# A change to a kernel

A Trainium2 kernel in Tile for eight cores. Each change is traced through the code before it is run; then its result is given, and at the end why.

## The inputs

From the reference program:

~~~python
kernel_name = 'mk_early_fusion_d1_tok_img1024_r4_52950c'
~~~

The reference program's inputs, by name, type and shape, before any split over the cores:

~~~text
x: bfloat16 [128, 3, 64, 64]
txt: bfloat16 [128, 32, 256]
L0_tok_W: bfloat16 [256, 768]
L0_tok_b: bfloat16 [256]
L0_tok_pos_emb: bfloat16 [16, 256]
L0_attn_W_qkv: bfloat16 [256, 768]
L0_attn_b_qkv: bfloat16 [768]
L0_attn_W_out: bfloat16 [256, 256]
L0_attn_b_out: bfloat16 [256]
L0_ffn_weight: bfloat16 [256, 256]
L0_ffn_ln_gamma: bfloat16 [256]
L0_ffn_ln_beta: bfloat16 [256]
~~~

## The kernel

This version passes the check below.

~~~python
import ml_dtypes
import numpy as np
from concourse import mybir
import concourse.bass as bass
from concourse.libnrt import PhysicalAddress
from concourse.kernels.custom_comms.operand import get_peer_info
ACT = mybir.ActivationFunctionType
ALU = mybir.AluOpType
AX = mybir.AxisListType
F32 = mybir.dt.float32
BF = mybir.dt.bfloat16
SCALE = 512.0 ** -0.5
MAGIC = 12582912.0
MASK_NEG = -1e30
SAFE = 1e30
CLIP = float(np.float32(128.0 - 1e-5)) / 128.0
EARLY = 40
def input_shard_spec():
    b = ("core_a", "core_b", "hbm")
    return {"x": (b, None, None, None), "txt": (b, None, None)}
def _core(me, logical):
    for pnc in range(8):
        c = PhysicalAddress(me.node_id, me.rid, pnc)
        if c.to_logical() == logical:
            return c
    raise AssertionError((me, logical))
C_ID, C_E, C_BO, C_E0, C_S, C_MA, C_MB, C_MK, C_SL, C_END = 0, 128, 256, 384, 512, 640, 768, 832, 840, 1224
def _consts():
    c = np.zeros((128, C_END), np.float32)
    p = np.arange(128)
    c[:, C_ID:C_ID + 128] = np.eye(128)
    for r in range(4):
        for a in range(2):
            for b in range(2):
                for d in range(16):
                    c[32 * r + 16 * a + d, C_E + (a * 2 + b) * 32 + 16 * b + d] = 1.0
    c[:, C_BO:C_BO + 128] = p[:, None] // 16 == p[None, :] // 16
    for k in range(16):
        c[k, C_MA + p[p % 16 == k]] = 1.0
    c[0, C_E0:C_E0 + 128] = 1.0
    c[32, C_E0:C_E0 + 128] = 1.0
    c[p % 16, C_S + p] = 1.0
    c[16, C_S:C_S + 128] = 1.0
    for q in range(64):
        c[(p < 16) & (p > q % 16), C_MB + q] = MASK_NEG
    for g in range(8):
        c[p // 16 == g, C_MK + g] = 1.0
    for j in range(3):
        for n in range(j, 16, 3):
            for g in range(8):
                c[g * 16 + n, C_SL + j * 128 + g * 16 + n // 3] = 1.0
    c = np.ascontiguousarray(c.astype(ml_dtypes.bfloat16)).view(np.float32)
    return c
def kernel(tc, ins, outs):
    nc = tc.nc
    out = outs[0]
    x, txt = ins["x"], ins["txt"]
    with tc.sbuf_pool(name="sb", bufs=1) as sb, tc.psum_pool(name="ps", bufs=1) as pp, tc.manual_schedule():
        def T(shape, dt, name):
            return sb.tile(shape, dt, name=name)
        ring = [0]
        def PS():
            ring[0] += 1
            if ring[0] % 8 in (2, 5, 7) and ring[0] < EARLY:
                return PJ()
            if ring[0] % 8 in (0, 4) and ring[0] < EARLY:
                return PF()
            return pp.tile([128, 512], F32, name="ps", tag="ps", bufs=3)
        def PJ():
            return pp.tile([128, 512], F32, name="pj", tag="pj", bufs=3)
        def PF():
            return pp.tile([128, 512], F32, name="pf", tag="pf", bufs=2)
        vcopy, acopy = nc.vector.tensor_copy, nc.scalar.copy
        txl = T([128, 2, 2, 256], BF, "txl")
        hi = T([128, 2, 256], BF, "hi")
        hbo = T([128, 2, 3, 256], BF, "hbo")
        xs = T([96, 2, 1024], BF, "xs")
        Wt = T([128, 2, 768], BF, "Wt")
        Wq = T([128, 2, 768], BF, "Wq")
        Wo = T([128, 2, 256], BF, "Wo")
        Wf = T([128, 2, 256], BF, "Wf")
        posb = T([128, 256], BF, "posb")
        bqr = T([128, 768], BF, "bqr")
        bor = T([128, 256], BF, "bor")
        lnr = T([128, 2, 2], BF, "lnr")
        cst = T([128, C_END], BF, "cst")
        mk = T([128, 8], F32, "mk")
        BDK = T([128, 96, 8, 16], BF, "BDK")
        BDV = T([128, 48, 8, 16, 2], BF, "BDV")
        every = {(hf, t): T([128, 8, 256], BF, f"every{hf}{t}") for hf in range(2) for t in range(3)}
        fo = {(hf, t): T([128, 256], BF, f"fo{hf}{t}") for hf in range(2) for t in range(3)}
        eps = T([128, 2], F32, "eps")
        ones = T([128, 128], F32, "ones")
        warm = T([128, 512], BF, "warm")
        xl = T([128, 6, 256], BF, "xl")
        xlT = T([128, 2, 768], BF, "xlT")
        st = T([128, 6, 6], F32, "st")
        mv = T([128, 6, 2], F32, "mv")
        rs = T([128, 6], F32, "rs")
        xr = T([96, 2, 4, 16, 16], BF, "xr")
        WR = T([128, 3, 3, 256], BF, "WR")
        xT = T([128, 3, 2, 2, 128], BF, "xT")
        WT = T([128, 6, 256], BF, "WT")
        bqc = T([128, 6], F32, "bqc")
        F = [T([128, 2, 8, 2, 48], BF, f"F{t}") for t in range(3)]
        Qc = T([128, 96, 16], BF, "Qc")
        Kc = T([128, 96, 16], BF, "Kc")
        Vc = T([128, 48, 16, 2], BF, "Vc")
        wf32 = T([128, 512], F32, "wf32")
        ws = T([128, 4], F32, "ws")
        beta = T([128, 4], F32, "beta")
        wq = T([128, 2, 256], BF, "wq")
        lng = T([128, 2, 2], F32, "lng")
        P = T([128, 32, 96], BF, "P")
        On = T([128, 96, 16], BF, "On")
        rc = T([128, 4, 384], F32, "rc")
        OT = T([128, 2, 2, 3, 128], BF, "OT")
        z = T([128, 2, 3, 256], BF, "z")
        xn = T([128, 2, 3, 2, 128], BF, "xn")
        st2 = T([128, 6, 6], F32, "st2")
        mv2 = T([128, 6, 2], F32, "mv2")
        rs2 = T([128, 6], F32, "rs2")
        offs = (0, 48, 80)
        cd = nc.inline_tensor(_consts())
        xsrc = x.rearrange("b c (p s r) w -> (b c p) s (r w)", p=2, s=2)
        sy = nc.sync.dma_start
        nc.scalar.dma_start(out=xs[:, 1, :], in_=xsrc[:, 1, :])
        sy(out=xs[:, 0, :], in_=xsrc[:, 0, :])
        sy(out=cst[:, 0:C_E], in_=cd[:, 0:C_E // 2].bitcast(BF))
        nc.scalar.dma_start(out=Wt[:], in_=ins["L0_tok_W"].rearrange("(h o) k -> o h k", h=2))
        sy(out=txl[:], in_=txt.rearrange("(h g) (q i) f -> (g q) h (i f)", h=2, q=16))
        sy(out=cst[:, C_E:C_SL], in_=cd[:, C_E // 2:C_SL // 2].bitcast(BF))
        nc.scalar.preload_act_table_set("natural_log_exp_and_others")
        nc.vector.memset(warm[:].bitcast(F32), 0.0)
        nc.vector.memset(posb[:], 0.0)
        nc.vector.memset(bqr[:], 0.0)
        sy(out=posb[0:16, :], in_=ins["L0_tok_pos_emb"][:, :])
        sy(out=posb[16:17, :], in_=ins["L0_tok_b"].rearrange("(a f) -> a f", a=1))
        sy(out=Wq[:], in_=ins["L0_attn_W_qkv"].rearrange("(h o) k -> o h k", h=2))
        sy(out=bqr[0:1, :], in_=ins["L0_attn_b_qkv"].rearrange("(a f) -> a f", a=1))
        nc.vector.memset(bor[:], 0.0)
        nc.vector.memset(eps[:, 0:1], 1e-5)
        nc.vector.memset(eps[:, 1:2], 1e-8)
        nc.vector.memset(ones[:], 1.0)
        nc.vector.memset(hbo[:].rearrange("p a b c -> p (a b c)").bitcast(F32), 0.0)
        nc.gpsimd.memset(BDV[:].rearrange("p a b c d -> p (a b c d)").bitcast(F32), 0.0)
        sy(out=Wf[:], in_=ins["L0_ffn_weight"].rearrange("(h o) k -> o h k", h=2))
        sy(out=Wo[:], in_=ins["L0_attn_W_out"].rearrange("(h o) k -> o h k", h=2))
        sy(out=cst[:, C_SL:C_END], in_=cd[:, C_SL // 2:C_END // 2].bitcast(BF))
        sy(out=bor[0:1, :], in_=ins["L0_attn_b_out"].rearrange("(a f) -> a f", a=1))
        sy(out=lnr[:, 0, :], in_=ins["L0_ffn_ln_gamma"].rearrange("(h p) -> p h", h=2))
        sy(out=lnr[:, 1, :], in_=ins["L0_ffn_ln_beta"].rearrange("(h p) -> p h", h=2))
        tv = txt.rearrange("(a g) n f -> g a n f", a=2)
        sy(out=hbo[5::16, :, 1:3, :].rearrange("p a j f -> p a (j f)"), in_=tv[:, :, 0:2, :].rearrange("g a n f -> g a (n f)"))
        for g in range(8):
            sy(out=hbo[16 * g + 6:16 * g + 16].rearrange("p a j f -> p a (j f)"), in_=tv[g, :, 2:32, :].rearrange("a (o j) f -> o a (j f)", j=3))
        ident = cst[:, C_ID:C_ID + 128]
        E = cst[:, C_E:C_E + 128].rearrange("p (k m) -> p k m", k=4)
        E0 = cst[:, C_E0:C_E0 + 128]
        def heat(n):
            pwm = PS()
            for k in range(n):
                nc.tensor.matmul(pwm[:], lhsT=warm[:, 0:128], rhs=warm[:], start=True, stop=True)
        def stats(t, src, st, mv):
            nc.vector.bn_stats(out=st[:, t, :], in_=src)
            nc.vector.bn_aggr(out=mv[:, t, :], in_=st[:, t, :])
        def rstd(sl, mv, rs, mul, k):
            nc.scalar.activation(rs[:, sl], mv[:, sl, 1], ACT.Ln, bias=eps[:, k:k + 1], scale=mul)
            nc.scalar.activation(rs[:, sl], rs[:, sl], ACT.Exp, scale=-0.5)
        heat(7)
        for s in range(2):
            vcopy(xr[:, s], xs[:, s, :].rearrange("p (r v w) -> p v r w", v=4, w=16))
        for phh in range(2):
            px = PS()
            pxb = px[:].bitcast(BF)
            for k in range(8):
                src = xr[:, k // 4, k % 4, phh * 8:(phh + 1) * 8, :].rearrange("p a b -> p (a b)")
                nc.tensor.transpose(pxb[:, k * 96:(k + 1) * 96], src, ident[0:96, 0:96])
            for c in range(3):
                src = pxb[:, 0:768].rearrange("p (k b c n) -> p c b n k", k=8, b=16, c=3)[:, c]
                dst = xT[:, c, phh].rearrange("p i m -> p (i m)").rearrange("p (b n k) -> p b n k", b=16, n=2)
                (vcopy if phh else acopy)(dst, src)
        for kp in range(2):
            pw = PS()
            pwb = pw[:].bitcast(BF)
            for kt in range(3):
                for oh in range(2):
                    nc.tensor.transpose(pwb[:, kt * 256 + oh * 128:kt * 256 + oh * 128 + 128], Wt[:, oh, (kp * 3 + kt) * 128:(kp * 3 + kt + 1) * 128], ident)
            (vcopy if kp else acopy)(WT[:, kp * 3:kp * 3 + 3, :].rearrange("p a b -> p (a b)"), pwb[:, 0:768])
        heat(2)
        def bns(t, src):
            nc.vector.bn_stats(out=st[:, t, :], in_=src)
        def agg(t):
            nc.vector.bn_aggr(out=mv[:, t, :], in_=st[:, t, :])
        nm = T([128, 6], F32, "nm")
        nc.gpsimd.tensor_copy(mk[:], cst[:, C_MK:C_MK + 8])
        for part in range(2):
            for u in (0, 1, 2):
                src = bqr[:] if u == 2 else Wq[:, u, :]
                if part == 0:
                    nc.gpsimd.tensor_copy(WR[:, u, 0:2, :].rearrange("p t (c d) -> p t c d", c=16), src.rearrange("p (c t d) -> p t c d", t=3, d=16)[:, 0:2])
                else:
                    nc.gpsimd.tensor_copy(WR[:, u, 2, :].rearrange("p (d c) -> p d c", d=16), src.rearrange("p (c t d) -> p t d c", t=3, d=16)[:, 2])
        def bias_cols():
            pb = PS()
            for ten in range(3):
                for h in range(2):
                    nc.tensor.matmul(pb[:, ten * 2 + h:ten * 2 + h + 1], lhsT=WR[:, 2, ten, h * 128:(h + 1) * 128], rhs=ident[:, 0:1], start=True, stop=True)
            vcopy(bqc[:], pb[:, 0:6])
        def rows(t):
            return txl[:, t % 2, t // 2 - 1, :]
        pe = [PS(), PS()]
        for i in range(2):
            o = pe[i][:, 0:256]
            for c in range(3):
                for phh in range(2):
                    nc.tensor.matmul(o, lhsT=xT[:, c, phh, i, :], rhs=WT[:, 2 * c + phh, :], start=(c == 0 and phh == 0), stop=False)
            nc.tensor.matmul(o, lhsT=cst[:, C_S:C_S + 128], rhs=posb[:], start=False, stop=True)
        heat(4)
        def nmean(sl):
            nc.vector.scalar_tensor_tensor(nm[:, sl], mv[:, sl, 0], -1.0, rs[:, sl], ALU.mult, ALU.mult)
        def a_norm(t, src):
            nc.scalar.activation(xl[:, t, :], src, ACT.Identity, bias=nm[:, t:t + 1], scale=rs[:, t:t + 1])
        def v_norm(t, src):
            nc.vector.tensor_scalar(xl[:, t, :], src, mv[:, t, 0:1], rs[:, t:t + 1], ALU.subtract, ALU.mult)
        bns(2, rows(2))
        bns(3, rows(3))
        agg(2)
        agg(3)
        rstd(slice(2, 4), mv, rs, 1.0, 0)
        bns(4, rows(4))
        bns(5, rows(5))
        agg(4)
        agg(5)
        nmean(slice(2, 4))
        bns(0, pe[0][:, 0:256])
        bns(1, pe[1][:, 0:256])
        agg(0)
        agg(1)
        a_norm(2, rows(2))
        rstd(slice(4, 6), mv, rs, 1.0, 0)
        a_norm(3, rows(3))
        rstd(slice(0, 2), mv, rs, 1.0, 0)
        v_norm(4, rows(4))
        v_norm(5, rows(5))
        nmean(slice(1, 2))
        v_norm(0, pe[0][:, 0:256])
        a_norm(1, pe[1][:, 0:256])
        pt = [PS()[:].bitcast(BF) for _ in range(2)]
        pi = [PS()[:].bitcast(BF) for _ in range(2)]
        for t in (2, 4, 3, 5, 0, 1):
            if t == 0:
                heat(2)
                bias_cols()
            for fh in range(2):
                dst = pi[fh][:, t * 128:(t + 1) * 128] if t < 2 else pt[fh][:, (t - 2) * 128:(t - 1) * 128]
                nc.tensor.transpose(dst, xl[:, t, fh * 128:(fh + 1) * 128], ident)
        for fh in range(2):
            dst = xlT[:, fh, :].rearrange("p (b n) -> p b n", b=16)[:, :, 16:48].rearrange("p b (q i) -> p b q i", i=2)
            src = pt[fh][:, 0:512].rearrange("p (i b q) -> p b q i", i=2, b=16)
            (vcopy if fh else acopy)(dst, src)
        for fh in range(2):
            dst = xlT[:, fh, :].rearrange("p (b n) -> p b n", b=16)[:, :, 0:16]
            src = pi[fh][:, 0:256].rearrange("p (b n) -> p b n", b=16)
            (vcopy if fh else acopy)(dst, src)
        for i in range(2):
            acopy(hi[:, i, :], pe[i][:, 0:256])
        def qkv(ten, h, eng):
            pair = [PS(), PS()]
            for hf in range(2):
                for fh in range(2):
                    nc.tensor.matmul(pair[hf][:, 0:384], lhsT=WR[:, fh, ten, h * 128:(h + 1) * 128], rhs=xlT[:, fh, hf * 384:(hf + 1) * 384], start=(fh == 0), stop=(fh == 1))
            return ten, h, eng, pair
        def qkv_out(ten, h, eng, pair):
            bias = bqc[:, ten * 2 + h:ten * 2 + h + 1]
            for hf in range(2):
                dst = F[ten][:, h, :, hf, :]
                src = pair[hf][:, 0:384].rearrange("p (g n) -> p g n", g=8)
                if eng[hf] == "a":
                    nc.scalar.activation(dst, src, ACT.Identity, bias=bias)
                else:
                    nc.vector.tensor_scalar(dst, src, bias, None, ALU.add)
        def shuffle(ten, engs):
            for cb in range(4):
                p = PS()
                for c_lo in range(2):
                    for g_lo in range(2):
                        lhsT = E[32 * cb:32 * cb + 32, c_lo * 2 + g_lo, :]
                        first, last = (c_lo == 0 and g_lo == 0), (c_lo == 1 and g_lo == 1)
                        for q in range(4):
                            rhs = F[ten][32 * cb:32 * cb + 32, :, 2 * q + g_lo, :, :].rearrange("p h a n -> p h (a n)")
                            o = p[32 * q:32 * q + 32, 0:384]
                            if ten == 2:
                                rhs = rhs.rearrange("p h (x y) -> p h x y", y=2)
                                o = o.rearrange("p (x h c y) -> p c h x y", h=2, c=2, y=2)[:, c_lo]
                            else:
                                o = o.rearrange("p (c h x) -> p c h x", c=2, h=2)[:, c_lo]
                            nc.tensor.matmul(o, lhsT=lhsT, rhs=rhs, start=first, stop=last, tile_position=(32 * cb, 32 * q))
                if ten == 2:
                    dst = Vc[:].rearrange("p x (h z k) y -> p z x h (k y)", h=2, z=4)[:, cb]
                    src = p[:, 0:384].rearrange("p (x h c) -> p x h c", h=2, c=4)
                else:
                    dst = (Kc if ten else Qc)[:].rearrange("p x (h z k) -> p z k h x", h=2, z=4)[:, cb]
                    src = p[:, 0:384].rearrange("p (c h x) -> p c h x", c=2, h=2)
                (acopy if engs[cb] == "a" else vcopy)(dst, src)
        def masks(x0, x1, gs):
            xh = slice(x0, x1)
            for g in gs:
                nc.vector.tensor_scalar(BDK[:, xh, g, :], Kc[:, xh, :], mk[:, g:g + 1], None, ALU.mult)
        def spread(dst, src, w):
            for g in range(8):
                r = slice(16 * g, 16 * g + 16)
                (nc.gpsimd if g in (1, 4, 6) else nc.sync).dma_start(out=dst(r, g), in_=src(r))
        nc.gpsimd.memset(BDK[:, 48:96].rearrange("p a b c -> p (a b c)").bitcast(F32), 0.0)
        wfl = Wf[:].rearrange("p a b -> p (a b)")
        wqg = T([128, 2, 256], BF, "wqg")
        bc = T([128, 2, 128], BF, "bc")
        br = T([128, 256], BF, "br")
        bh = T([128, 256], BF, "bh")
        nc.vector.memset(br[:], 0.0)
        k0 = qkv(1, 0, "av")
        k1 = qkv(1, 1, "av")
        v0 = qkv(2, 0, "aa")
        qkv_out(*k0)
        qkv_out(*k1)
        qkv_out(*v0)
        shuffle(1, "avav")
        spread(lambda r, g: BDK[r, 48:96, g, :], lambda r: Kc[r, 48:96, :], 0)
        v1 = qkv(2, 1, "aa")
        qkv_out(*v1)
        q0 = qkv(0, 0, "aa")
        masks(0, 48, range(4))
        q1 = qkv(0, 1, "av")
        qkv_out(*q0)
        qkv_out(*q1)
        shuffle(2, "avav")
        spread(lambda r, g: BDV[r, :, g].rearrange("p x c y -> p x (c y)"), lambda r: Vc[r].rearrange("p x c y -> p x (c y)"), 0)
        masks(0, 48, range(4, 8))
        shuffle(0, "aaaa")
        heat(3)
        def ffn_weights():
            nc.vector.tensor_reduce(out=ws[:, 0:1], in_=Wf[:].rearrange("p a b -> p (a b)"), axis=AX.X, op=ALU.add, apply_absolute_value=True)
            pbt = PS()
            nc.tensor.matmul(pbt[:, 0:1], lhsT=ones[:], rhs=ws[:, 0:1], start=True, stop=True)
            nc.vector.tensor_scalar(beta[:, 0:1], pbt[:, 0:1], 1.0 / 65536.0, None, ALU.mult)
            nc.vector.tensor_scalar(beta[:, 1:2], beta[:, 0:1], 1e-5, None, ALU.add)
            nc.vector.reciprocal(beta[:, 2:3], beta[:, 1:2])
            nc.vector.tensor_scalar(wf32[:], wfl, beta[:, 2:3], MAGIC, ALU.mult, ALU.add)
            nc.vector.tensor_scalar(wf32[:], wf32[:], MAGIC, 1.0, ALU.subtract, ALU.min)
            nc.vector.tensor_scalar(wq[:].rearrange("p a b -> p (a b)"), wf32[:], -1.0, None, ALU.max)
            for fh in range(2):
                nc.vector.tensor_scalar(wqg[:, fh, :], wq[:, fh, :], lng[:, 0, fh:fh + 1], None, ALU.mult)
        def ffn_bias():
            pbt = PS()
            for fh in range(2):
                nc.tensor.matmul(pbt[:, 0:256], lhsT=bc[:, fh, :], rhs=wq[:, fh, :], start=(fh == 0), stop=(fh == 1))
            vcopy(bh[:], pbt[:, 0:256])
            vcopy(br[0:1, :], bh[0:1, :])
            nc.vector.tensor_tensor(br[32:33, :], pbt[32:33, 0:256], bh[32:33, :], ALU.subtract)
        nc.gpsimd.tensor_copy(lng[:], lnr[:])
        for fh in range(2):
            nc.gpsimd.tensor_copy(bc[:, fh, :], lnr[:, 1, fh:fh + 1].to_broadcast([128, 128]))
        for e in every.values():
            nc.gpsimd.memset(e[:].rearrange("p a b -> p (a b)").bitcast(F32), 0.0)
        def VO(x):
            return BDV[:, x // 2].rearrange("p g c y -> p y (g c)")[:, x % 2]
        acc = T([128, 12], F32, "acc")
        identf = T([128, 128], F32, "identf")
        nc.gpsimd.tensor_copy(identf[:], ident)
        def raw_scores(ps, bk, last):
            for j in range(3):
                n = (3 - j) * 16
                for o4 in range(4):
                    x0 = 3 * (bk * 4 + o4) + j
                    c0 = o4 * 96 + offs[j]
                    nc.tensor.matmul(ps[:, c0:c0 + n], lhsT=BDK[:, x0].rearrange("p a b -> p (a b)"),
                                     rhs=Qc[:, x0:x0 + 3 - j, :].rearrange("p a b -> p (a b)"), start=(j == 0 and o4 == 0), stop=False)
                oo = ps[:, 0:384].rearrange("p (o k) -> p o k", o=4)[:, :, offs[j]:offs[j] + 16]
                nc.tensor.matmul(oo, lhsT=cst[:, C_MA:C_MA + 128], rhs=cst[:, C_MB:C_MB + 64].rearrange("p (o k) -> p o k", o=4), start=False, stop=(last and j == 2))
        def scores(bk):
            ps = PS()
            raw_scores(ps, bk, True)
            nc.scalar.activation(P[:, bk * 4:(bk + 1) * 4, :].rearrange("p o k -> p (o k)"), ps[:, 0:384], ACT.Exp, scale=SCALE, accum_out=acc[:, bk:bk + 1])
        def pv(pc):
            po, pn = PF(), PJ()
            Pp = P[:, pc * 8:(pc + 1) * 8, :]
            for j in range(3):
                n = (3 - j) * 16
                oo = pn[:, 0:384].rearrange("p (o k) -> p o k", o=8)[:, :, 16 * j:48]
                nc.tensor.matmul(oo, lhsT=cst[:, C_BO:C_BO + 128], rhs=Pp[:, :, offs[j]:offs[j] + n], start=(j == 0), stop=(j == 2))
            for j in range(3):
                n = (3 - j) * 16
                for o8 in range(8):
                    o = pc * 8 + o8
                    nc.tensor.matmul(po[:, o8 * 48 + 16 * j:o8 * 48 + 48], lhsT=VO(3 * o + j), rhs=P[:, o, offs[j]:offs[j] + n], start=(j == 0 and o8 == 0), stop=(j == 2 and o8 == 7))
            r = rc[:, pc]
            nc.scalar.activation(r, pn[:, 0:384], ACT.Ln)
            nc.scalar.activation(r, r, ACT.Exp, scale=-1.0, accum_out=acc[:, 8 + pc:9 + pc])
            hf = pc // 2
            tx = On[:, hf * 48:hf * 48 + 48, :].rearrange("p (j o) c -> p o j c", j=3)[:, 8 * (pc % 2):8 * (pc % 2) + 8]
            nc.vector.tensor_tensor(tx, po[:, 0:384].rearrange("p (o j c) -> p o j c", j=3, c=16), r.rearrange("p (o j c) -> p o j c", j=3, c=16), ALU.mult)
        def unshuffle(hf, engs):
            for gb in range(4):
                p = PS() if gb < 3 else PF()
                r = slice(32 * gb, 32 * gb + 32)
                for c_lo in range(2):
                    for g_lo in range(2):
                        for cb in range(4):
                            o = p[32 * cb:32 * cb + 32, 0:192].rearrange("p (h t g q) -> p g h t q", h=2, t=3, g=2)[:, g_lo]
                            s = On[r, hf * 48:hf * 48 + 48, :].rearrange("p (t q) (h z) -> p z h t q", h=2, t=3)[:, 2 * cb + c_lo]
                            first, last = (g_lo == 0 and c_lo == 0), (g_lo == 1 and c_lo == 1)
                            nc.tensor.matmul(o, lhsT=E[r, g_lo * 2 + c_lo, :], rhs=s, start=first, stop=last, tile_position=(32 * gb, 32 * cb))
                dst = OT[:, hf].rearrange("p h t (z m) -> p z (h t) m", z=4)[:, gb]
                (acopy if engs[gb] == "a" else vcopy)(dst, p[:, 0:192].rearrange("p (a m) -> p a m", m=32))
        nm2 = T([128, 6], F32, "nm2")
        zT = T([128, 2, 3, 2, 128], BF, "zT")
        proj = {}
        h2 = T([128, 2, 3, 256], BF, "h2")
        def resid(o, hf, t, last):
            nc.tensor.matmul(o, lhsT=ident, rhs=hbo[:, hf, t, :], start=True, stop=False)
            nc.tensor.matmul(o, lhsT=cst[:, C_SL + t * 128:C_SL + (t + 1) * 128], rhs=hi[:, hf, :], start=False, stop=False)
            nc.tensor.matmul(o, lhsT=E0, rhs=bor[:], start=False, stop=False)
            for h in range(2):
                nc.tensor.matmul(o, lhsT=OT[:, hf, h, t, :], rhs=Wo[:, h, :], start=False, stop=(last and h == 1))
        def project(hf, t):
            proj[hf, t] = PJ()[:, 0:256]
            resid(proj[hf, t], hf, t, True)
        def stat2(hf, t):
            k = hf * 3 + t
            sl = slice(k, k + 1)
            nc.vector.bn_stats(out=st2[:, k, :], in_=proj[hf, t])
            nc.vector.bn_aggr(out=mv2[:, k, :], in_=st2[:, k, :])
        def rnorm(hf):
            sl = slice(hf * 3, hf * 3 + 3)
            rstd(sl, mv2, rs2, 1.001, 1)
            nc.vector.scalar_tensor_tensor(nm2[:, sl], mv2[:, sl, 0], -1.0, rs2[:, sl], ALU.mult, ALU.mult)
        def norm2(hf, t, eng):
            k = hf * 3 + t
            if eng == "a":
                nc.scalar.activation(z[:, hf, t, :], proj[hf, t], ACT.Identity, bias=nm2[:, k:k + 1], scale=rs2[:, k:k + 1])
            else:
                nc.vector.tensor_scalar(z[:, hf, t, :], proj[hf, t], mv2[:, k, 0:1], rs2[:, k:k + 1], ALU.subtract, ALU.mult)
        def keep(hf, t, eng="a"):
            (acopy if eng == "a" else vcopy)(h2[:, hf, t, :], proj[hf, t])
        pend = {}
        def trans2(hf, t):
            p2 = PS()
            p2b = p2[:].bitcast(BF)
            for fh in range(2):
                nc.tensor.transpose(p2b[:, fh * 128:(fh + 1) * 128], z[:, hf, t, fh * 128:(fh + 1) * 128], ident)
            pend[hf, t] = p2b
        def zcopy(hf, t):
            acopy(zT[:, hf, t].rearrange("p a b -> p (a b)"), pend[hf, t][:, 0:256])
        def ffn(hf, t):
            o = PF()[:, 0:256]
            nc.tensor.matmul(o, lhsT=E0, rhs=br[:], start=True, stop=False)
            for fh in range(2):
                nc.tensor.matmul(o, lhsT=zT[:, hf, t, fh, :], rhs=wqg[:, fh, :], start=False, stop=(fh == 1))
            pend[hf, t] = o
        def fout(hf, t):
            o = pend[hf, t]
            nc.vector.scalar_tensor_tensor(fo[hf, t][:], o, beta[:, 0:1], h2[:, hf, t, :], ALU.mult, ALU.add)
        og = out.rearrange("(r h g) (o j) f -> h j (g o) r f", r=8, h=2, j=3)
        zmx = T([128, 2, 2, 2], F32, "zmx")
        cand = T([128, 2, 2, 2], F32, "cand")
        chk = T([128, 2], F32, "chk")
        chks = T([128, 8, 2], F32, "chks")
        nc.gpsimd.memset(chks[:], 0.0)
        top = T([1, 2], F32, "top")
        tb = T([1, 2], BF, "tb")
        fl = T([1, 2], F32, "fl")
        flag = T([1, 1], mybir.dt.int32, "flag")
        def extremes(hf):
            v = zT[:, hf].rearrange("p t f m -> p f t m")
            for k, op in enumerate((ALU.max, ALU.min)):
                nc.vector.tensor_reduce(out=zmx[:, hf, k, :], in_=v, axis=AX.XY, op=op)
        def local_max():
            for fh in range(2):
                nc.vector.tensor_scalar(cand[:, fh], zmx[:, :, :, fh], lng[:, 0, fh:fh + 1], lng[:, 1, fh:fh + 1], ALU.mult, ALU.add)
            nc.vector.tensor_reduce(out=chk[:, 0:1], in_=cand[:].rearrange("p a b c -> p (a b c)"), axis=AX.X, op=ALU.max, apply_absolute_value=True)
        def exchange(k):
            cc.remote_dma_broadcast_einops(chks[:], chk[:], remote_sem=cc.sems[k], repeat="R p f -> S p R f")
            cc.wait_inc(cc.sems[k], 16, acquire=[chks[:]])
        def global_max():
            red = T([128, 2], F32, f"red{len(pend)}")
            nc.vector.tensor_reduce(out=red[:], in_=chks[:].rearrange("p r k -> p k r"), axis=AX.X, op=ALU.max)
            pt = PS()
            for k in range(2):
                nc.tensor.transpose(pt[0:1, k * 128:(k + 1) * 128], red[:, k:k + 1], identf[:])
            nc.vector.tensor_reduce(out=top[:], in_=pt[0:1, 0:256].rearrange("p (k m) -> p k m", k=2), axis=AX.X, op=ALU.max)
        def verdict():
            nc.vector.tensor_scalar(tb[:, 0:1], top[:, 0:1], CLIP, None, ALU.mult)
            vcopy(tb[:, 1:2], top[:, 0:1])
            nc.vector.tensor_tensor(fl[:, 0:1], tb[:, 0:1], tb[:, 1:2], ALU.not_equal)
            nc.vector.tensor_scalar(fl[:, 1:2], top[:, 1:2], SAFE, None, ALU.is_le)
            nc.vector.tensor_scalar(fl[:, 1:2], fl[:, 1:2], -1.0, 1.0, ALU.mult, ALU.add)
            nc.vector.tensor_tensor(flag[:], fl[:, 0:1], fl[:, 1:2], ALU.add)
        def exact():
            g8 = T([8, 128], BF, "g8")
            pt = PS()
            nc.tensor.transpose(pt[:].bitcast(BF)[0:8, 0:128], cst[:, C_MK:C_MK + 8], ident)
            vcopy(g8[:], pt[:].bitcast(BF)[0:8, 0:128])
            sm = T([128, 384], F32, "sm")
            mt = T([128, 3, 8], F32, "mt")
            m8 = T([8, 4, 96], F32, "m8")
            nm8 = T([8, 4, 96], BF, "nm8")
            for e in every.values():
                nc.gpsimd.memset(e[:].rearrange("p a b -> p (a b)").bitcast(F32), 0.0)
            for bk in range(8):
                ps = PS()
                raw_scores(ps, bk, True)
                acopy(sm[:], ps[:, 0:384])
                back = PS()
                for i in range(3):
                    pt = PS()
                    nc.tensor.transpose(pt[:, 0:128], sm[:, i * 128:(i + 1) * 128], identf[:])
                    nc.vector.tensor_reduce(out=mt[:, i, :], in_=pt[:, 0:128].rearrange("p (g c) -> p g c", g=8), axis=AX.X, op=ALU.max)
                for i in range(3):
                    nc.tensor.transpose(back[0:8, i * 128:(i + 1) * 128], mt[:, i, :], identf[:])
                vcopy(m8[:].rearrange("p a b -> p (a b)"), back[0:8, 0:384])
                for a, b in ((16, 48), (32, 64), (32, 80)):
                    nc.vector.tensor_tensor(m8[:, :, a:a + 16], m8[:, :, a:a + 16], m8[:, :, b:b + 16], ALU.max)
                vcopy(m8[:, :, 48:64], m8[:, :, 16:32])
                vcopy(m8[:, :, 64:80], m8[:, :, 32:48])
                vcopy(m8[:, :, 80:96], m8[:, :, 32:48])
                nc.vector.tensor_scalar(nm8[:], m8[:], -1.0, None, ALU.mult)
                ps = PS()
                raw_scores(ps, bk, False)
                nc.tensor.matmul(ps[:, 0:384], lhsT=g8[:], rhs=nm8[:].rearrange("p a b -> p (a b)"), start=False, stop=True)
                nc.scalar.activation(P[:, bk * 4:(bk + 1) * 4, :].rearrange("p o k -> p (o k)"), ps[:, 0:384], ACT.Exp, scale=SCALE)
            for pc in range(4):
                pv(pc)
            for hf in range(2):
                unshuffle(hf, "avav")
                for t in range(3):
                    project(hf, t)
                    stat2(hf, t)
                    keep(hf, t)
                rnorm(hf)
                for t in range(3):
                    norm2(hf, t, "v")
                    trans2(hf, t)
                    zcopy(hf, t)
                extremes(hf)
            local_max()
            exchange(7)
            global_max()
            lim = T([128, 2], F32, "lim")
            pt = PS()
            nc.tensor.matmul(pt[:, 0:1], lhsT=ones[0:1, :], rhs=top[:, 0:1], start=True, stop=True)
            for k in range(2):
                nc.vector.tensor_scalar(lim[:, k:k + 1], pt[:, 0:1], CLIP if k == 0 else -CLIP, None, ALU.mult)
            xc = T([128, 128], F32, "xc")
            for hf in range(2):
                for t in range(3):
                    o = PF()[:, 0:256]
                    for fh in range(2):
                        nc.vector.tensor_scalar(xc[:], zT[:, hf, t, fh, :], lng[:, 0, fh:fh + 1], lng[:, 1, fh:fh + 1], ALU.mult, ALU.add)
                        nc.vector.tensor_scalar(zT[:, hf, t, fh, :], xc[:], lim[:, 0:1], lim[:, 1:2], ALU.min, ALU.max)
                    for fh in range(2):
                        nc.tensor.matmul(o, lhsT=zT[:, hf, t, fh, :], rhs=wq[:, fh, :], start=(fh == 0), stop=(fh == 1))
                    pend[hf, t] = o
                    fout(hf, t)
            for hf in range(2):
                for t in range(3):
                    cc.remote_dma_broadcast_einops(every[hf, t][:], fo[hf, t][:], remote_sem=cc.sems[8], repeat="R p f -> S p R f")
            cc.wait_inc(cc.sems[8], 96, acquire=[e[:] for e in every.values()])
            for hf in range(2):
                for t in range(3):
                    nc.sync.dma_start(out=og[hf, t], in_=every[hf, t][:])
        def send(hf, t):
            k = hf * 3 + t
            dst, src = every[hf, t], fo[hf, t]
            recv = cc.sems[k]
            for arm in tc.SwitchCoreId([mybir.EngineType.Pool, mybir.EngineType.SP], n=512):
                r = arm.logical % 8
                base = arm.logical - r
                me = arm.pa
                if r == 0:
                    if k == 0:
                        cc.wait_entry_barrier(synchronizes=[e[:] for e in every.values()] + [chks[:]])
                    n = 0
                    for q in range(1, 8):
                        n += bin(get_peer_info(_core(me, base + q), me).peer_dma_mask).count("1")
                    nc.sync.dma_start(out=og[hf, t, :, 0, :], in_=src[:])
                    cc.wait_inc(recv, n, acquire=[dst[:]])
                    nc.sync.dma_start(out=og[hf, t, :, 1:8, :], in_=dst[:, 1:8, :])
                else:
                    to = _core(me, base)
                    info = get_peer_info(me, to)
                    cc.remote_dma(dst[:, r], src[:], remote_sem=recv, pid=to.pnc, routing_id=to.rid, dma_engine_mask=info.peer_dma_mask)
        scores(0)
        scores(1)
        ffn_weights()
        for k in range(2, 6):
            scores(k)
        pv(0)
        scores(6)
        pv(1)
        scores(7)
        pv(2)
        unshuffle(0, "avav")
        ffn_bias()
        pv(3)
        tiles = [(hf, t) for hf in range(2) for t in range(3)]
        zeng = "vavava"
        with tc.collective(replica_groups=[list(range(8))], shared_outs=[e[:] for e in every.values()] + [chks[:]], sems=9) as cc:
            for t in range(3):
                project(0, t)
            stat2(0, 0)
            keep(0, 0)
            stat2(0, 1)
            keep(0, 1)
            stat2(0, 2)
            unshuffle(1, "avav")
            rnorm(0)
            keep(0, 2)
            norm2(0, 0, "v")
            trans2(0, 0)
            norm2(0, 1, "a")
            project(1, 0)
            trans2(0, 1)
            zcopy(0, 0)
            norm2(0, 2, "v")
            ffn(0, 0)
            project(1, 1)
            trans2(0, 2)
            zcopy(0, 1)
            stat2(1, 0)
            keep(1, 0)
            ffn(0, 1)
            project(1, 2)
            zcopy(0, 2)
            extremes(0)
            fout(0, 0)
            send(0, 0)
            ffn(0, 2)
            stat2(1, 1)
            keep(1, 1)
            fout(0, 1)
            send(0, 1)
            stat2(1, 2)
            rnorm(1)
            keep(1, 2)
            fout(0, 2)
            send(0, 2)
            norm2(1, 0, "v")
            trans2(1, 0)
            norm2(1, 1, "a")
            trans2(1, 1)
            norm2(1, 2, "v")
            trans2(1, 2)
            zcopy(1, 0)
            ffn(1, 0)
            zcopy(1, 1)
            ffn(1, 1)
            zcopy(1, 2)
            ffn(1, 2)
            fout(1, 0)
            send(1, 0)
            fout(1, 1)
            send(1, 1)
            fout(1, 2)
            send(1, 2)
            extremes(1)
            local_max()
            nc.vector.tensor_reduce(out=chk[:, 1:2], in_=acc[:], axis=AX.X, op=ALU.max)
            exchange(6)
            global_max()
            verdict()
            redo = nc.values_load(flag[0:1, 0:1], min_val=0, max_val=2)
            with tc.If(redo != 0):
                exact()
~~~

## The check

Each version is built for the chip and then run in the instruction-level simulator with its race detector on. The run must end, and the outputs must be finite and agree with the reference within bounds. A version can fail by a data race, a semaphore race, a deadlock, NaN or inf, wrong values, a read of memory that it has not written, or a refusal by the build. The simulator fills memory that was never written with NaN and refuses most reads of bytes that still belong to an earlier tile. Tile gives a tile its slot at its first write; tiles of one tag take their slots in the order in which the code first writes them, while other ready work may be reordered; a deadlock over slots is found when the kernel is built.

## Change 1, to the kernel above

~~~diff
--- before.py
+++ after.py
@@ -461,29 +461,35 @@
             o = pend[hf, t]
             nc.vector.scalar_tensor_tensor(fo[hf, t][:], o, beta[:, 0:1], h2[:, hf, t, :], ALU.mult, ALU.add)
         og = out.rearrange("(r h g) (o j) f -> h j (g o) r f", r=8, h=2, j=3)
-        zmx = T([128, 2, 2, 2], F32, "zmx")
-        cand = T([128, 2, 2, 2], F32, "cand")
+        run = T([128, 2, 2, 128], BF, "run")
+        zmx = T([128, 2, 2], F32, "zmx")
+        cand = T([128, 2, 2], F32, "cand")
         chk = T([128, 2], F32, "chk")
-        chks = T([128, 8, 2], F32, "chks")
-        nc.gpsimd.memset(chks[:], 0.0)
+        chks = [T([128, 8, 2], F32, f"chks{k}") for k in range(2)]
+        for k in range(2):
+            nc.gpsimd.memset(chks[k][:], 0.0)
         top = T([1, 2], F32, "top")
         tb = T([1, 2], BF, "tb")
         fl = T([1, 2], F32, "fl")
         flag = T([1, 1], mybir.dt.int32, "flag")
-        def extremes(hf):
-            v = zT[:, hf].rearrange("p t f m -> p f t m")
+        def extremes(hf, t):
             for k, op in enumerate((ALU.max, ALU.min)):
-                nc.vector.tensor_reduce(out=zmx[:, hf, k, :], in_=v, axis=AX.XY, op=op)
+                if (hf, t) == (0, 1):
+                    nc.vector.tensor_tensor(run[:, k], zT[:, 0, 0], zT[:, 0, 1], op)
+                elif (hf, t) != (0, 0):
+                    nc.vector.tensor_tensor(run[:, k], run[:, k], zT[:, hf, t], op)
         def local_max():
+            for k, op in enumerate((ALU.max, ALU.min)):
+                nc.vector.tensor_reduce(out=zmx[:, k, :], in_=run[:, k], axis=AX.X, op=op)
             for fh in range(2):
-                nc.vector.tensor_scalar(cand[:, fh], zmx[:, :, :, fh], lng[:, 0, fh:fh + 1], lng[:, 1, fh:fh + 1], ALU.mult, ALU.add)
-            nc.vector.tensor_reduce(out=chk[:, 0:1], in_=cand[:].rearrange("p a b c -> p (a b c)"), axis=AX.X, op=ALU.max, apply_absolute_value=True)
+                nc.vector.tensor_scalar(cand[:, fh], zmx[:, :, fh], lng[:, 0, fh:fh + 1], lng[:, 1, fh:fh + 1], ALU.mult, ALU.add)
+            nc.vector.tensor_reduce(out=chk[:, 0:1], in_=cand[:].rearrange("p a b -> p (a b)"), axis=AX.X, op=ALU.max, apply_absolute_value=True)
         def exchange(k):
-            cc.remote_dma_broadcast_einops(chks[:], chk[:], remote_sem=cc.sems[k], repeat="R p f -> S p R f")
-            cc.wait_inc(cc.sems[k], 16, acquire=[chks[:]])
-        def global_max():
-            red = T([128, 2], F32, f"red{len(pend)}")
-            nc.vector.tensor_reduce(out=red[:], in_=chks[:].rearrange("p r k -> p k r"), axis=AX.X, op=ALU.max)
+            cc.remote_dma_broadcast_einops(chks[k][:], chk[:], remote_sem=cc.sems[6 + k], repeat="R p f -> S p R f")
+            cc.wait_inc(cc.sems[6 + k], 16, acquire=[chks[k][:]])
+        def global_max(k):
+            red = T([128, 2], F32, f"red{k}")
+            nc.vector.tensor_reduce(out=red[:], in_=chks[k][:].rearrange("p r k -> p k r"), axis=AX.X, op=ALU.max)
             pt = PS()
             for k in range(2):
                 nc.tensor.transpose(pt[0:1, k * 128:(k + 1) * 128], red[:, k:k + 1], identf[:])
@@ -492,8 +498,7 @@
             nc.vector.tensor_scalar(tb[:, 0:1], top[:, 0:1], CLIP, None, ALU.mult)
             vcopy(tb[:, 1:2], top[:, 0:1])
             nc.vector.tensor_tensor(fl[:, 0:1], tb[:, 0:1], tb[:, 1:2], ALU.not_equal)
-            nc.vector.tensor_scalar(fl[:, 1:2], top[:, 1:2], SAFE, None, ALU.is_le)
-            nc.vector.tensor_scalar(fl[:, 1:2], fl[:, 1:2], -1.0, 1.0, ALU.mult, ALU.add)
+            nc.vector.tensor_scalar(fl[:, 1:2], top[:, 1:2], SAFE, None, ALU.is_gt)
             nc.vector.tensor_tensor(flag[:], fl[:, 0:1], fl[:, 1:2], ALU.add)
         def exact():
             g8 = T([8, 128], BF, "g8")
@@ -541,10 +546,10 @@
                     norm2(hf, t, "v")
                     trans2(hf, t)
                     zcopy(hf, t)
-                extremes(hf)
+                    extremes(hf, t)
             local_max()
-            exchange(7)
-            global_max()
+            exchange(1)
+            global_max(1)
             lim = T([128, 2], F32, "lim")
             pt = PS()
             nc.tensor.matmul(pt[:, 0:1], lhsT=ones[0:1, :], rhs=top[:, 0:1], start=True, stop=True)
@@ -578,7 +583,7 @@
                 me = arm.pa
                 if r == 0:
                     if k == 0:
-                        cc.wait_entry_barrier(synchronizes=[e[:] for e in every.values()] + [chks[:]])
+                        cc.wait_entry_barrier(synchronizes=[e[:] for e in every.values()] + [c[:] for c in chks])
                     n = 0
                     for q in range(1, 8):
                         n += bin(get_peer_info(_core(me, base + q), me).peer_dma_mask).count("1")
@@ -604,7 +609,7 @@
         pv(3)
         tiles = [(hf, t) for hf in range(2) for t in range(3)]
         zeng = "vavava"
-        with tc.collective(replica_groups=[list(range(8))], shared_outs=[e[:] for e in every.values()] + [chks[:]], sems=9) as cc:
+        with tc.collective(replica_groups=[list(range(8))], shared_outs=[e[:] for e in every.values()] + [c[:] for c in chks], sems=9) as cc:
             for t in range(3):
                 project(0, t)
             stat2(0, 0)
@@ -631,7 +636,6 @@
             ffn(0, 1)
             project(1, 2)
             zcopy(0, 2)
-            extremes(0)
             fout(0, 0)
             send(0, 0)
             ffn(0, 2)
@@ -650,6 +654,9 @@
             trans2(1, 1)
             norm2(1, 2, "v")
             trans2(1, 2)
+            extremes(0, 1)
+            extremes(0, 2)
+            nc.vector.tensor_reduce(out=chk[:, 1:2], in_=acc[:], axis=AX.X, op=ALU.max)
             zcopy(1, 0)
             ffn(1, 0)
             zcopy(1, 1)
@@ -660,14 +667,15 @@
             send(1, 0)
             fout(1, 1)
             send(1, 1)
+            extremes(1, 0)
             fout(1, 2)
             send(1, 2)
-            extremes(1)
+            extremes(1, 1)
+            extremes(1, 2)
             local_max()
-            nc.vector.tensor_reduce(out=chk[:, 1:2], in_=acc[:], axis=AX.X, op=ALU.max)
-            exchange(6)
-            global_max()
+            exchange(0)
+            global_max(0)
             verdict()
             redo = nc.values_load(flag[0:1, 0:1], min_val=0, max_val=2)
-            with tc.If(redo != 0):
+            with tc.If(redo != 0, preferred_fallthrough_block=False):
                 exact()
~~~

### Trace

1. Inventory, in the diff's order.
   - `run` [128,2,2,128] BF is new. `zmx` and `cand` shrink to [128,2,2], and `chks` becomes a list of two [128,8,2] F32 tiles, each memset on gpsimd.
   - `extremes(hf, t)` becomes per-tile `tensor_tensor` max/min into `run`. `local_max` gains two reduces.
   - `exchange(k)` uses `chks[k]` and `cc.sems[6 + k]`. `global_max(k)` names its tile `red{k}`.
   - `verdict` uses one `is_gt` in place of `is_le` and an affine.
   - `exact` calls `extremes(hf, t)` inside its t loop, then `exchange(1)` and `global_max(1)`.
   - The entry barrier and `shared_outs` list both `chks` tiles.
   - `extremes(0)` before `fout(0, 0)` is gone. (0,1), (0,2) and the `acc` reduce now follow `trans2(1, 2)`; (1,0) sits between `send(1, 1)` and `fout(1, 2)`; (1,1) and (1,2) come after `send(1, 2)`.
   - The `If` gains `preferred_fallthrough_block=False`.

2. Shapes. `zT[:, hf, t]` comes from [128,2,3,2,128], giving [128,2,128]. `run[:, k]` is also [128,2,128]. `nc.vector.tensor_tensor(run[:, k], zT[:, 0, 0], zT[:, 0, 1], op)` follows the out, in0, in1, op order of `tensor_tensor(tx, po..., r..., ALU.mult)`. Both inputs are SBUF bf16 starting at partition 0, so the different-quadrant hang that the Trainium skill describes on its VectorE page (perf modes) does not arise. The reduce of `run[:, k]` over X gives [128,2], the shape of `zmx[:, k, :]`. `cand[:, fh]` and `zmx[:, :, fh]` are both [128,2]. The flattened `cand` has 4 columns reduced to one. Shapes close.

3. Is `run` written before it is read? Main-path calls are (0,1), (0,2), (1,0), (1,1), (1,2). The first fills both k planes from `zT[:,0,0]` and `zT[:,0,1]`; later calls combine in place at identical indices, which no shifted overlap disturbs. In `exact` the sequence is (0,0), which does nothing, then (0,1), which overwrites both planes, then the rest. All six tiles are covered each time, and stale extremes do not survive into the second pass.

4. Is each zT tile written before its `extremes`? `zcopy(0, 0)`, `zcopy(0, 1)` and `zcopy(0, 2)` all precede `send(0, 0)`, so they precede (0,1) and (0,2). `zcopy(1, 0)`, `zcopy(1, 1)` and `zcopy(1, 2)` precede `fout(1, 0)`, and (1,0) comes after `send(1, 1)`. In `exact`, `zcopy(hf, t)` is the line directly before `extremes(hf, t)`. ScalarE writes and VectorE reads are on tracked tiles, so the ordering waits are generated from the accesses.

5. Does `acc` have all 12 columns before the moved reduce? `scores(0)` to `scores(7)` write columns 0 to 7 through `accum_out`, and `pv(0)` to `pv(3)` write 8 to 11. All lie before the collective opens. `chk[:, 1:2]` is written then, and `chk[:, 0:1]` by `local_max`, so `exchange(0)` reads both columns written. Closed.

6. Values. Max and min of bf16 select existing values, so regrouping changes nothing. Over both halves, the max and min per fh give the same absolute extreme after the affine: an affine of a set reaches its extremes at the set's max or min, whatever gamma's sign. Previously each half kept its own pair, but the final maximum is the same.
   For `fl[:, 1:2]`, `1 - (top <= SAFE)` equals `top > SAFE` for every non-NaN value. NaN would differ: the old form gave 1, the new gives 0. Does a NaN reach `top`? `acc` holds sums of exponentials and reciprocals; as long as none of them overflows, finite inputs give a finite sum, and an inf would still compare greater. The flag stays in 0..2.

7. Semaphores. `exchange(0)` uses `cc.sems[6]` and `exchange(1)` uses `cc.sems[7]`; the old code passed 6 and 7 directly. `send` uses k = 0..5, and the final broadcast uses `cc.sems[8]` with 96. With `sems=9` all indices fit and none is shared. Each exchange waits for 16, as before. The sender, receiver and acquired tile agree: `chks[k][:]` appears in both the broadcast and the `acquire`.

8. Can a peer's write to `chks` meet a local access? Both tiles are memset on gpsimd before the collective, and both are named in `synchronizes` and `shared_outs`, so neither early memset is left outside the barrier list. In the taken branch, a fast core's second exchange now lands in `chks[1]` while a slow core may still reduce `chks[0]`; separate bytes remove that meeting. In the untaken branch `chks[1]` is only memset, never read. `chk` rewritten in `exact` follows the broadcast that reads it, a tracked dependency with no new access.

9. Names. The `for k in range(2)` at kernel level leaves k bound there, but `exchange(k)`, `global_max(k)`, `send` and `extremes` each bind their own. In `global_max`, `chks[k]` and `red{k}` are used before the inner k loop rebinds k. `red0` and `red1` are distinct tags, each written once.

10. Does the new VectorE order close a cycle over PSUM slots? Tag `pf` has 2 slots. `ffn(1, 2)` takes the slot of `ffn(1, 0)`, which `fout(1, 0)` must release. VectorE's work before `fout(1, 0)` is now (0,1), (0,2) and the `acc` reduce, needing only earlier zcopies and activations; none needs `ffn(1, 2)`. ScalarE runs `zcopy(1, 2)` from `trans2(1, 2)`, already on the PE side. (1,0) before `fout(1, 2)` needs `zcopy(1, 0)` only. Half 0: removing `extremes(0)` ahead of `fout(0, 0)` only takes work away. `ffn(0, 2)` reuses the slot that `fout(0, 0)`, written before it, releases. No cycle. The `ps` sequence of first writes is unchanged.

11. Space. Growth is about 1 KiB for `run`, plus a small tile or two. The large tiles sum to roughly 180 KiB against about 208 KiB usable on the Trainium skill's SBUF page, so the growth fits.

12. The `If`. `preferred_fallthrough_block=False` concerns block placement by its name; the condition `redo != 0` and the call `exact()` are unchanged. The argument's handling is not among the printed lines, and the Trainium skill does not say.

13. Weighing. No read precedes its write, no semaphore is shared, and no slot cycle appears. The riskiest new access is the second landing buffer `chks[1]`; the `synchronizes` and `shared_outs` lines close it. The in-place `run` chain closes on the `(0, 1)` arm, which refills it. The forecast is that this version should pass, with the residual doubt on the new `If` argument.

Verdict before the run: it passes the check (chance of passing: 88 in 100).

### Result

The version passed the check.

## Why change 1 passed

A near version failed with a data race:

~~~text
concourse.bass_interp.WorkerRaceCondition: Worker process crashed during simulation: 1 (exit code 1), 2 (exit code 1), 3 (exit code 1), 4 (exit code 1), 5 (exit code 1), 6 (exit code 1), 7 (exit code 1), 8 (exit code 1)
Worker 1 raised bass_rust.RaceCondition: Multi-core race on chks_656: prior op issued by core 0, current op issued by core 7 (detected on core 0)
WRITE(chks_656) without proper synchronization with prior op READ(chks_656) which is core 0 DVE instruction #103, but this WRITE is only synchronized with core 0 DVE instructions through #102.
[cut]
~~~

From that version to this one (the hunks that bear on the fault; 2 others are left out):

~~~diff
--- before.py
+++ after.py
@@ -13,5 +13,5 @@
 MAGIC = 12582912.0
 MASK_NEG = -1e30
-SAFE = 0.0
+SAFE = 1e30
 CLIP = float(np.float32(128.0 - 1e-5)) / 128.0
 EARLY = 40
@@ -462,27 +462,33 @@
             nc.vector.scalar_tensor_tensor(fo[hf, t][:], o, beta[:, 0:1], h2[:, hf, t, :], ALU.mult, ALU.add)
         og = out.rearrange("(r h g) (o j) f -> h j (g o) r f", r=8, h=2, j=3)
-        zmx = T([128, 2, 2, 2], F32, "zmx")
-        cand = T([128, 2, 2, 2], F32, "cand")
+        run = T([128, 2, 2, 128], BF, "run")
+        zmx = T([128, 2, 2], F32, "zmx")
+        cand = T([128, 2, 2], F32, "cand")
         chk = T([128, 2], F32, "chk")
-        chks = T([128, 8, 2], F32, "chks")
-        nc.gpsimd.memset(chks[:], 0.0)
+        chks = [T([128, 8, 2], F32, f"chks{k}") for k in range(2)]
+        for k in range(2):
+            nc.gpsimd.memset(chks[k][:], 0.0)
         top = T([1, 2], F32, "top")
         tb = T([1, 2], BF, "tb")
         fl = T([1, 2], F32, "fl")
         flag = T([1, 1], mybir.dt.int32, "flag")
-        def extremes(hf):
-            v = zT[:, hf].rearrange("p t f m -> p f t m")
+        def extremes(hf, t):
             for k, op in enumerate((ALU.max, ALU.min)):
-                nc.vector.tensor_reduce(out=zmx[:, hf, k, :], in_=v, axis=AX.XY, op=op)
+                if (hf, t) == (0, 1):
+                    nc.vector.tensor_tensor(run[:, k], zT[:, 0, 0], zT[:, 0, 1], op)
+                elif (hf, t) != (0, 0):
+                    nc.vector.tensor_tensor(run[:, k], run[:, k], zT[:, hf, t], op)
         def local_max():
+            for k, op in enumerate((ALU.max, ALU.min)):
+                nc.vector.tensor_reduce(out=zmx[:, k, :], in_=run[:, k], axis=AX.X, op=op)
             for fh in range(2):
-                nc.vector.tensor_scalar(cand[:, fh], zmx[:, :, :, fh], lng[:, 0, fh:fh + 1], lng[:, 1, fh:fh + 1], ALU.mult, ALU.add)
-            nc.vector.tensor_reduce(out=chk[:, 0:1], in_=cand[:].rearrange("p a b c -> p (a b c)"), axis=AX.X, op=ALU.max, apply_absolute_value=True)
+                nc.vector.tensor_scalar(cand[:, fh], zmx[:, :, fh], lng[:, 0, fh:fh + 1], lng[:, 1, fh:fh + 1], ALU.mult, ALU.add)
+            nc.vector.tensor_reduce(out=chk[:, 0:1], in_=cand[:].rearrange("p a b -> p (a b)"), axis=AX.X, op=ALU.max, apply_absolute_value=True)
         def exchange(k):
-            cc.remote_dma_broadcast_einops(chks[:], chk[:], remote_sem=cc.sems[k], repeat="R p f -> S p R f")
-            cc.wait_inc(cc.sems[k], 16, acquire=[chks[:]])
-        def global_max():
-            red = T([128, 2], F32, f"red{len(pend)}")
-            nc.vector.tensor_reduce(out=red[:], in_=chks[:].rearrange("p r k -> p k r"), axis=AX.X, op=ALU.max)
+            cc.remote_dma_broadcast_einops(chks[k][:], chk[:], remote_sem=cc.sems[6 + k], repeat="R p f -> S p R f")
+            cc.wait_inc(cc.sems[6 + k], 16, acquire=[chks[k][:]])
+        def global_max(k):
+            red = T([128, 2], F32, f"red{k}")
+            nc.vector.tensor_reduce(out=red[:], in_=chks[k][:].rearrange("p r k -> p k r"), axis=AX.X, op=ALU.max)
             pt = PS()
             for k in range(2):
@@ -493,6 +499,5 @@
             vcopy(tb[:, 1:2], top[:, 0:1])
             nc.vector.tensor_tensor(fl[:, 0:1], tb[:, 0:1], tb[:, 1:2], ALU.not_equal)
-            nc.vector.tensor_scalar(fl[:, 1:2], top[:, 1:2], SAFE, None, ALU.is_le)
-            nc.vector.tensor_scalar(fl[:, 1:2], fl[:, 1:2], -1.0, 1.0, ALU.mult, ALU.add)
+            nc.vector.tensor_scalar(fl[:, 1:2], top[:, 1:2], SAFE, None, ALU.is_gt)
             nc.vector.tensor_tensor(flag[:], fl[:, 0:1], fl[:, 1:2], ALU.add)
         def exact():
@@ -542,8 +547,8 @@
                     trans2(hf, t)
                     zcopy(hf, t)
-                extremes(hf)
+                    extremes(hf, t)
             local_max()
-            exchange(7)
-            global_max()
+            exchange(1)
+            global_max(1)
             lim = T([128, 2], F32, "lim")
             pt = PS()
@@ -579,5 +584,5 @@
                 if r == 0:
                     if k == 0:
-                        cc.wait_entry_barrier(synchronizes=[e[:] for e in every.values()] + [chks[:]])
+                        cc.wait_entry_barrier(synchronizes=[e[:] for e in every.values()] + [c[:] for c in chks])
                     n = 0
                     for q in range(1, 8):
@@ -605,5 +610,5 @@
         tiles = [(hf, t) for hf in range(2) for t in range(3)]
         zeng = "vavava"
-        with tc.collective(replica_groups=[list(range(8))], shared_outs=[e[:] for e in every.values()] + [chks[:]], sems=9) as cc:
+        with tc.collective(replica_groups=[list(range(8))], shared_outs=[e[:] for e in every.values()] + [c[:] for c in chks], sems=9) as cc:
             for t in range(3):
                 project(0, t)
@@ -661,13 +668,14 @@
             fout(1, 1)
             send(1, 1)
+            extremes(1, 0)
             fout(1, 2)
             send(1, 2)
-            extremes(1)
+            extremes(1, 1)
+            extremes(1, 2)
             local_max()
-            nc.vector.tensor_reduce(out=chk[:, 1:2], in_=acc[:], axis=AX.X, op=ALU.max)
-            exchange(6)
-            global_max()
+            exchange(0)
+            global_max(0)
             verdict()
             redo = nc.values_load(flag[0:1, 0:1], min_val=0, max_val=2)
-            with tc.If(redo != 0):
+            with tc.If(redo != 0, preferred_fallthrough_block=False):
                 exact()
~~~

The easiest break is one buffer receiving two exchanges. In the near version both `exchange(6)` and `exchange(7)` pushed into the single `chks`. `SAFE = 0.0` made `exact()` run, because the maximum of `acc`'s positive sums exceeds 0. A core that finished its first `global_max` early could push again.

The message shows core 7 writing `chks_656` while core 0's DVE read, #103, was still unordered; the write was synchronized only through #102. The message does not name the line of that read, but it is the `tensor_reduce` of `chks` in the first `global_max`: no other VectorE instruction reads `chks`, and the second `global_max` reads only after core 7's second push has landed. Core 7's first exchange needs core 0's push, not the end of core 0's reduction. `cc.wait_inc` orders the local core's later accesses to the acquired buffer; it tells no peer that a read has finished. That rule is settled from the tools' source; the message shows its effect.

Here `exchange(0)` pushes into `chks[0]` and `exchange(1)` into `chks[1]`, both covered by `synchronizes` and `shared_outs`, so the second push cannot reach bytes still being reduced. With `SAFE = 1e30` the branch is likely not entered, so the simulator pass most likely did not run the second exchange. The kernel before the change still shared `chks`; its protection was that untaken branch.

On a chip. No chip run of this version is shown, and a pass in the simulator leaves that open.

The trace in hindsight. The forecast was right. Step 8 names the fault that the near version shows, though this pass likely did not exercise it: a fast core's second exchange "now lands in `chks[1]`" while a slow core may still reduce `chks[0]`.

Step 7 is false in "Each exchange waits for 16": `cc.wait_inc` executes nothing by default, and later accesses to the acquired `chks[k]` wait for 16.

Step 12 left the `If` argument open; the pass settles that it builds. The exact path was likely not run, so step 3's second pass over `run` and step 8's taken branch are argued from code only.

To carry over. When a buffer receives two successive all-core pushes, check that every core's read of the first is ordered before any peer's second push; a local receive count does not do it. Check also whether the run takes the branch that makes the second push.
